# A change to a kernel

A Trainium2 kernel in raw Bass. Each change is traced through the code before it is run; then its result is given, and at the end why.

## The kernel

This version passes the check below. Parts that the changes do not touch are left out, as marked.

~~~python
import math
from contextlib import ExitStack
import concourse.bass as bass
from concourse import mybir
ALU = mybir.AluOpType
ACT = mybir.ActivationFunctionType
AX = mybir.AxisListType
F32 = mybir.dt.float32
I32 = mybir.dt.int32
U32 = mybir.dt.uint32
ds = bass.ds
P = 128
# ... lines 13 to 15 left out
NST = 64
TOK = HID + 1
# ... lines 18 to 21 left out
class Steps:
    def __init__(self, eng, sem, per_unit=0):
        self.eng, self.sem, self.per = eng, sem, per_unit
        self.base, self.before, self.n = 0, 0, 0
    def begin(self):
        self.before, self.n = self.base + self.n, 0
    def unit(self, u):
        self.base, self.n = self.before + u * self.per, 0
    def end(self):
        assert self.n == self.per, (self.sem, self.n, self.per)
    def after(self, units):
        self.base, self.n = self.before + units * self.per, 0
    def __call__(self, ins):
        ins.then_inc(self.sem, 1)
        self.n += 1
        return self.base + self.n
    def wait(self):
        self.eng.wait_ge(self.sem, self.base + self.n)
# ... lines 40 to 78 left out
def tokenizer(nc, mem, io, loads, sem, sb, pb):
# ... lines 80 to 108 left out
    (loaded, x_in, vst, pst, chain, g_re, g_im, g_sb, g_ps, w16, powers16, powers_v, powers_p, powers_a, u_re, u_im,
     u_act, q_block, k_ps, k_sb, t_ps, t_sb, begun, cls_in, fetched, eye, emptied) = (sem("tk_" + n) for n in (
# ... lines 111 to 122 left out
    with nc.Block() as block:
        @block.sync
        def _(sp):
# ... lines 126 to 135 left out
            for dst, src in loads:
                sp.dma_start(dst, src).then_inc(fetched, 16)
# ... lines 138 to 179 left out
        def _(pool):
# ... lines 181 to 187 left out
            nc.gpsimd.affine_select(out=mem["eye8"][:, :, :], in_=mem["eye8"][:, :, :], compare_op=ALU.not_equal,
                                    fill=1.0, base=0, pattern=[[1, BATCH], [-1, BATCH]], channel_multiplier=0
# ... lines 190 to 214 left out
            for m, j in ((1, 1), (2, 2), (4, 3)):
# ... lines 216 to 218 left out
                for q, (u, v, op) in enumerate(((wr, wi, ALU.subtract), (wi, wr, ALU.add))):
# ... lines 220 to 239 left out
            def block_im(k, p, first):
                s.unit(k)
                if not first:
# ... lines 243 to 260 left out
        def _(dve):
# ... lines 262 to 334 left out
            def block_re(k, p, first):
                s.unit(k)
                if not first:
# ... lines 338 to 359 left out
        def _(pe):
            def products(k, p, first):
# ... lines 362 to 364 left out
                if not first:
# ... lines 366 to 369 left out
                for i in range(HB // 2):
                    for r in range(2):
                        for j in range(2):
                            for q in range(2):
                                rows = slice(q * NST, (q + 1) * NST)
                                outs = slice((2 * j + q) * NB, (2 * j + q + 1) * NB)
                                last = nc.tensor.matmul(ps[outs, p, i * n:(i + 1) * n],
                                                        QB[rows, p, r, j * HB // 2 + i, :],
                                                        U[rows, p, r, j * HB // 2 + i, :],
# ... lines 379 to 416 left out
        src, r, b = src[:, t, :], rstd[:, t:t + 1], nmr[:, t:t + 1]
    else:
        src, r, b = src[:, ds(t, 1), :], rstd[:, ds(t, 1)], nmr[:, ds(t, 1)]
    return nc.scalar.activation(out, src, ACT.Identity, bias=b, scale=r)
# ... lines 421 to 423 left out
        src, m, r = h[:, t, :], mv[:, t, 0:1], rstd[:, t:t + 1]
    else:
        src, m, r = h[:, ds(t, 1), :], mv[:, ds(t, 1), 0], rstd[:, ds(t, 1)]
# ... lines 427 to 445 left out
def banded_attention(nc, mem, w, loads, sem, sb, pb):
# ... lines 447 to 457 left out
    S = sb("ba_s", [P, 2, 2, TOK])
# ... lines 459 to 480 left out
    z = {n: sem("ba_" + n) for n in names}
    FIRST, REST = (slice(0, 2), slice(CLS, TILES)), (slice(2, CLS),)
    with nc.Block() as block:
        @block.sync
        def _(sp):
            for dst, src in loads:
                sp.dma_start(dst, src).then_inc(z["fetched"], 16)
# ... lines 488 to 525 left out
        def _(act):
# ... lines 527 to 552 left out
            def body(u, p, first, more):
# ... lines 554 to 556 left out
                if not first:
# ... lines 558 to 560 left out
                if not first:
# ... lines 562 to 590 left out
        def _(dve):
# ... lines 592 to 638 left out
            def body(u, p, first, more):
                s.base, s.n = s.before + (0 if first else (BAND + FINISH) * u - FINISH), 0
# ... lines 641 to 644 left out
                if not first:
# ... lines 646 to 651 left out
                if not first:
                    add(u - 1, 1 - p)
                assert s.n == BAND + (0 if first else FINISH)
# ... lines 655 to 663 left out
            s.base, s.n = s.before + (BAND + FINISH) * BATCH - FINISH, 0
# ... lines 665 to 693 left out
        def _(pe):
# ... lines 695 to 796 left out
            def body(u, p, first, more):
# ... lines 798 to 801 left out
                if not first:
                    turn_probs(u - 1, 1 - p)
                turn(u + 1)
                if not first:
# ... lines 806 to 808 left out
                if not first:
                    turn_out(u - 1)
                values(u + 1, 1 - p)
                if not first:
# ... lines 813 to 849 left out
def split_product(nc, out, lhs, rhs, start, stop):
    for i, (a, b) in enumerate(((0, 0), (0, 1), (1, 0))):
# ... lines 852 to 856 left out
NT = (2 * BATCH * TOK + NE * (P - 1)) // P
# ... lines 858 to 862 left out
def routed_experts(nc, mem, w, d, loads, sem, sb, pb):
    h, ident = mem["h"], mem["ident"]
    LOW, TAKEN = -3.0e38, -3.2e38
# ... lines 866 to 869 left out
    top = sb("ex_top", [P, TILES, 8])
    rep = sb("ex_rep", [P, TILES, 8])
# ... lines 872 to 876 left out
    before = sb("ex_before", [P, P])
# ... lines 878 to 888 left out
    base = sb("ex_base", [P, NE])
# ... lines 890 to 925 left out
    z = {n: sem("ex_" + n, n in ("scattered", "scattered_first")) for n in names}
    x_in = [sem("ex_x_in%d" % b) for b in range(XBUFS)]
    y_out = [sem("ex_y_out%d" % b) for b in range(3)]
    def rows_of(t):
        return BATCH if t == CLS else P
    with nc.Block() as block:
        @block.sync
        def _(sp):
            for dst, src in loads:
                sp.dma_start(dst, src).then_inc(z["fetched"], 16)
            sp.wait_ge(z["owned"], 1)
            rows = [None] * NT
            def load(t):
                if t == FULL:
                    sp.wait_ge(z["owned"], 2)
                rows[t] = nc.sync.value_load(row_i[0:1, t:t + 1], min_val=0, max_val=(ROW_TILES - 1) * P)
# ... lines 942 to 947 left out
                sp.dma_start(xin[:, t % XBUFS, :], x_rows[ds(rows[t], P), :]).then_inc(x_in[t % XBUFS], 16)
# ... lines 949 to 959 left out
        def _(pool):
# ... lines 961 to 966 left out
            s(g.affine_select(out=before[:, :], in_=before[:, :], compare_op=ALU.is_ge, fill=0.0, base=-1,
                              pattern=[[1, P]], channel_multiplier=-1))
            s(g.affine_select(out=valid[:, CLS:TILES], in_=valid[:, CLS:TILES], compare_op=ALU.is_ge, fill=0.0,
                              base=BATCH - 1, pattern=[[0, 1]], channel_multiplier=-1))
            s(g.iota(nth[:, :], [[1, NT]], base=0, channel_multiplier=0, allow_small_or_imprecise_dtypes=True))
            s(g.iota(base[:, :], [[REGION * P, NE]], base=1, channel_multiplier=0, allow_small_or_imprecise_dtypes=True))
            s(g.iota(region[:, :], [[REGION, NE]], base=0, channel_multiplier=0, allow_small_or_imprecise_dtypes=True))
# ... lines 974 to 1023 left out
        def _(dve):
# ... lines 1025 to 1027 left out
            s(nc.vector.memset(rep[:, :, 2:8], LOW))
# ... lines 1029 to 1035 left out
            def choose(g):
# ... lines 1037 to 1041 left out
                for t in range(lo, hi):
                    s(nc.vector.max(out=top[:, t, :], in_=lg[:, t, :]))
                s.wait()
                s(nc.vector.tensor_copy(rep[:, lo:hi, 0:2], top[:, lo:hi, 0:2]))
                s.wait()
                for t in range(lo, hi):
                    s(nc.vector.match_replace(out=lr[:, t, :], in_to_replace=rep[:, t, :], in_values=lg[:, t, :],
                                              imm_value=TAKEN))
# ... lines 1050 to 1058 left out
            def place_rows(g):
                lo, hi = GROUPS[g]
                dve.wait_ge(z["rank_ps"], g + 1)
                s(tt(place[:, lo:hi, :], rank[:, lo:hi, :], bc(base[:, :], 1, hi - lo), ALU.add))
# ... lines 1063 to 1138 left out
            def differences():
                s(tt(wt[:, :, :], lg[:, :, 0:NE], top[:, :, 0:1].broadcast_to([P, TILES, NE]), ALU.subtract))
                s.wait()
                dve.sem_inc(z["d_ready"], 1)
            def packing():
                s(stt(delta[:, :], cum[:, 0:NE], float(P), base[:, :], ALU.mult, ALU.subtract))
                s(stt(jump[:, :], ahead[:, :], -float(FULL), cum[:, 0:NE], ALU.add, ALU.add))
                s(stt(limit[:, :], used[:, :], float(P), base[:, :], ALU.mult, ALU.add))
# ... lines 1147 to 1237 left out
        def _(pe):
            mm = nc.tensor.matmul
            def turn(u):
# ... lines 1241 to 1243 left out
                rows, tiles = (BATCH, 1) if u == BATCH else (P, 2)
                for t in range(tiles):
                    for k in range(KC):
                        last = nc.tensor.transpose(ps[:, XB + u % 2, k * 2 * P + t * P:k * 2 * P + t * P + rows],
                                                   xn[0:rows, 2 * u + t, k * P:(k + 1) * P],
                                                   ident[0:rows, 0:rows])
                last.then_inc(z["x_ps"], 1)
            def gate(u):
                pe.wait_ge(z["xs_ready"], u + 1)
                g = next(g for g, (lo, hi) in enumerate(GROUPS) if lo <= 2 * u < hi)
# ... lines 1254 to 1330 left out
def fused_attention(nc, mem, w, d, loads, sem, sb, pb):
    ident, zt, h = mem["ident"], mem["z"], mem["h"]
    pos_i, share, y_rows = mem["pos_i"], mem["share"], d["y_rows"]
    NH, DH, R, KEEP, FILL = 16, 16, 64, 51, 5
    ROUNDS = -(-KEEP // 8)
    LAST = KEEP - 8 * (ROUNDS - 1)
# ... lines 1337 to 1359 left out
    v = sb("fa_v", [P, 2, 2, NH, STRIP])
    v2 = sb("fa_v2", [P, 2, 2, SEQ])
    vc8 = sb("fa_vc8", [BATCH, 2 * SEQ])
    vcb = sb("fa_vcb", [NH, 2, SEQ])
    v2c = sb("fa_v2c", [P, 2, SEQ])
    vblk = sb("fa_vblk", [P, 2, NH, STRIP])
    nm = sb("fa_nm", [P, 2, NH])
    nms = sb("fa_nms", [P, 2, 2, 2, NH // 2])
    mT = sb("fa_mT", [NH, 2, SEQ])
    nmc = sb("fa_nmc", [NH, 1])
    pc = sb("fa_pc", [NH, TOK])
    pcT = sb("fa_pcT", [P, 2, 2, NH])
    eT = sb("fa_eT", [P, 8, 2 * SEQ])
    e0T = sb("fa_e0T", [P, 2, TOK])
    cx = sb("fa_cx", [P, 2, QUADS, TOKP])
    sm = sb("fa_sm", [P, 33])
    rs = sb("fa_rs", [P, 33])
    rsb = sb("fa_rsb", [P, QUADS, TOKP])
    ccT = sb("fa_ccT", [P, QUADS, BATCH])
    E2 = sb("fa_e2", [P, 2, W5])
    WK = sb("fa_wk", [P, 2, W5])
    s2row = sb("fa_s2row", [1, TOK])
    nm2 = sb("fa_nm2", [P, 2])
# ... lines 1383 to 1390 stand in the diff
    wT = sb("fa_wT", [P, 2, 2 * P])
    wTc = sb("fa_wTc", [P, 2 * P])
    wcm = sb("fa_wcm", [P, 2, BATCH, BATCH])
    d8 = sb("fa_d8", [BATCH, BATCH])
    sg = sb("fa_sg", [P, 2])
    sbo = sb("fa_sbo", [P, SEQ])
    dm = sb("fa_dm", [P, KC, NH])
    got = sb("fa_got", [P, 2, 2, SEQ])
    late = got[0:BATCH].rearrange("p t a n -> p (t a n)")
    E2c, WKc, s2c = late[:, 0:W5], late[:, W5:2 * W5], late[:, 2 * W5:2 * W5 + TOK]
    at = sb("fa_at", [P, 2, 2], U32)
    bs, av, dev = sb("fa_bs", [P, 2, 6]), sb("fa_av", [P, 2, 2]), sb("fa_dev", [P, 2, 2])
    v2all = qs[:, 0, 0:BATCH * 2 * SEQ].bitcast(F32).rearrange(
        "p (b c n) -> p b c n", b=BATCH, c=2)
    ps = pb("fa_ps", [P, 8, 512])
    SB, ST, CB, FB = 0, 4, 6, 7
    names = ("norm_ready", "pst", "vst", "vtop", "vfin", "ast", "sig_ready", "w_ready", "wo_ready", "sbo_ps", "sbo_ready", "const_ready",
             "xnc_ready", "xct_ps", "xct_sb", "vc_ps", "vc_ready", "vc_out", "vc_in", "v2c_in", "xn_ready", "zb_ready", "x_ps", "x_taken",
             "q_ps", "q_taken", "k_ps", "k_taken", "qh_ready", "kh_ready", "ql_ready", "kl_ready", "blk_ready", "vblk_ready",
             "q_out", "k_out", "q_in", "k_in", "q2_ps", "q2_taken", "v_ps", "va_taken", "v2_taken", "v2_out", "cq_ps", "mc_ready",
             "pc_ready", "s2row_ready", "s2row_out", "s_ps", "max_done", "nmh_ready", "nms_ready", "mt_ps", "mt_taken", "m_in", "pt_ps",
             "pt_taken", "s2_ps", "m2_ready", "e2_ready", "wk_done", "wk_ready", "wt_ps", "wt_taken", "wc_ps", "wc_taken", "ck_ps",
             "e0_ready", "st_ps", "e_ready", "quad_ps", "cx_taken", "sm_out", "sm_in", "rs_ready", "rs_out",
             "rsb_in", "cn_ready", "cc_ready", "proj_ps", "z_added", "fetched", "s2c_in", "m2c_ready", "e2c_ready", "wkc_ready",
# ... lines 1415 to 1421 stand in the diff
    HEADS_AT = {10: (0, 1), 11: (2, 3), 12: (4, 5), 13: (6, 7), 14: (8, 9), 15: (10, 11), 16: (12, 13), 17: (14, 15)}
    MAXES_AT = {11: (0, 1), 12: (2, 3), 13: (4, 5), 14: (6, 7), 15: (8, 9), 16: (10, 11), 17: (12, 13, 14, 15)}
    def bank(j):
        return SB + 2 * ((j + 1) % 2 if j < 10 else j % 2)
    def staged(eng, body):
        body(0, 0, True, True, True, True)
        with eng.Fori(0, 2) as i:
            body(2 * i + 1, 1, False, True, True, True)
            body(2 * i + 2, 0, False, True, True, True)
        for u in range(5, BATCH):
            body(u, u % 2, False, u + 1 < BATCH, u + 2 < BATCH, False)
    def slots(strips):
        return strips[:, :, 0:LONG].rearrange("r p (h n) -> r p h n", h=NH)
    def head(j, lo, n):
        return slice(j * TOK + lo, j * TOK + lo + n)
    def group(g):
        return slice(8 * g, 8 * g + 8)
    with nc.Block() as block:
        @block.sync
        def _(sp):
            def class_row(u):
                return d["fa_vc"][u:u + 1, :] if isinstance(u, int) else d["fa_vc"][ds(u, 1), :]
            def class_values(u, p):
# ... lines 1445 to 1455 left out
            def strips_out(u, p, part, a, ready, out, read):
# ... lines 1457 to 1459 left out
                src, dst = (qhl, khl)[part], d["fa_qk"][part, p, a]
                for c in range(KC):
                    sp.dma_start(dst[:, 8 * c:8 * c + 8, :].rearrange("d h n -> h d n"), src[:, a, c, :]).then_inc(z[out], 16)
# ... lines 1463 to 1485 left out
            def values_out(u, p):
                sp.wait_ge(z["v2_taken"], 2 * u + 2)
                dst = d["fa_v2"][u] if isinstance(u, int) else d["fa_v2"][ds(u, 1)].rearrange("o p c n -> (o p) c n")
                sp.dma_start(dst, v2[:, p]).then_inc(z["v2_out"], 16)
# ... lines 1490 to 1542 left out
            for dst, src in loads:
                sp.dma_start(dst, src).then_inc(z["fetched"], 16)
# ... lines 1545 to 1562 left out
        def _(pool):
# ... lines 1564 to 1571 left out
            def routed_rows(u):
# ... lines 1573 to 1576 left out
                pool.sem_inc(z["pool_go"], 1)
# ... lines 1578 to 1580 left out
            def deviations(u):
# ... lines 1582 to 1585 left out
                pool.sem_inc(z["pool_go"], 1)
# ... lines 1587 to 1592 left out
                pool.sem_inc(z["pool_go"], 1)
# ... lines 1594 to 1610 left out
            step(g.tensor_scalar(w["o"][:, :, :], w["o"][:, :, :], sg[:, 0:1], None, ALU.mult))
# ... lines 1612 to 1614 left out
            step(g.affine_select(out=dm[:, :, :], in_=dm[:, :, :], compare_op=ALU.is_ge, fill=0.0, base=0,
                                 pattern=[[128, KC], [-16, NH]], channel_multiplier=1))
            step(g.affine_select(out=dm[:, :, :], in_=dm[:, :, :], compare_op=ALU.is_ge, fill=0.0, base=15,
                                 pattern=[[-128, KC], [16, NH]], channel_multiplier=-1))
            def base(u):
# ... lines 1620 to 1623 left out
                pool.wait_ge(z["qh_ready"], u + 1)
                g.tensor_tensor(qhl[:, 1], qf[:, p], qhl[:, 0], ALU.subtract).then_inc(z["ql_ready"], 1)
                pool.wait_ge(z["kh_ready"], u + 1)
                g.tensor_tensor(khl[:, 1], kf[:, :, :], khl[:, 0], ALU.subtract).then_inc(z["kl_ready"], 1)
            def class_blocks(u, p):
                if not isinstance(u, int) or u:
                    pool.wait_ge(z["cq_ps"], u)
                    pool.wait_ge(z["ck_ps"], u)
                pool.wait_ge(z["q_taken"], KC * (u + 1))
                pool.wait_ge(z["k_taken"], KC * (u + 1))
                g.tensor_tensor(qblk[:, :, :], qf[:, p, :, 0:1].broadcast_to([P, KC, NH]), dm[:, :, :], ALU.mult
                                ).then_inc(z["blk_ready"], 1)
                g.tensor_tensor(kblk[:, :, :], kf[:, :, 0:1].broadcast_to([P, KC, NH]), dm[:, :, :], ALU.mult
                                ).then_inc(z["blk_ready"], 1)
            def class_values(u, p):
                pool.wait_ge(z["vc_in"], 16 * (u + 1))
                if not isinstance(u, int) or u >= 2:
                    pool.wait_ge(z["quad_ps"], QUADS * (u - 1))
                g.tensor_tensor(vblk[0:NH, p, :, 0:DH], vcb[:, p, :].rearrange("k (h d) -> k h d", h=NH),
                                bc(ident[0:NH, 0:NH], 2, DH), ALU.mult).then_inc(z["vblk_ready"], 1)
            def shared_context(u, p):
                pool.wait_ge(z["rsb_in"], 64 * (u + 1))
                g.tensor_tensor(cx[:, p, :, 0:TOK], cx[:, p, :, 0:TOK], rsb[:, :, 0:TOK], ALU.mult
# ... lines 1647 to 1657 stand in the diff
                                ).then_inc(z["nms_ready"], 1)
            def body(u, p, first, more, two, three):
                if more:
                    base(u + 1)
                    low_parts(u + 1, 1 - p)
# ... lines 1663 to 1672 stand in the diff
                    routed_rows(u + 3)
                if more:
                    low_maxima(u + 1, 0)
                    low_maxima(u + 1, 1)
            low_parts(0, 0)
            class_blocks(0, 0)
            pool.wait_ge(z["sbo_ready"], 1)
            base(0)
            pool.wait_ge(z["xnc_ready"], 1)
            step(g.memset(zt[:, CLS, :], 0.0))
            step(g.tensor_tensor(zt[0:BATCH, CLS, :], xnc[0:BATCH, :], sbo[0:BATCH, :], ALU.add))
            step(g.memset(vblk[:, :, :, :], 0.0))
            step(g.tensor_copy(vblk[0:NH, 0, :, DH], ident[0:NH, 0:NH]))
            step(g.tensor_copy(vblk[0:NH, 1, :, DH], ident[0:NH, 0:NH]))
            deviations(1)
            routed_rows(2)
            low_maxima(0, 0)
            low_maxima(0, 1)
            class_values(0, 0)
            staged(pool, body)
            shared_context(BATCH - 1, 1)
        @block.scalar
        def _(act):
            cp = nc.scalar.activation
            cp(sg[:, 1:2], w["lam"][:, :], ACT.Exp, scale=-1.0).then_inc(z["ast"], 1)
            act.wait_ge(z["normc_ready"], 1)
            normalised(nc, mem, h, CLS, xnc[:, :]).then_inc(z["xnc_ready"], 1)
            def rows(u):
# ... lines 1701 to 1752 left out
                cp(e0T[0:NH, p, SEQ:TOK], pc[:, 0:1], ACT.Copy).then_inc(z["e0_ready"], 1)
            def turned_class_probs(u, p):
                act.wait_ge(z["pt_ps"], u + 1)
                cp(pcT[:, p, :, :], ps[:, FB, 0:2 * NH].rearrange("p (c h) -> p c h", c=2), ACT.Copy
                   ).then_inc(z["pt_taken"], 1)
            def turned_maxima(u, k):
                act.wait_ge(z["mt_ps"], 2 * u + k + 1)
                if not isinstance(u, int) or u:
                    act.wait_ge(z["m_in"], 16 * (2 * u + k - 1))
                cp(mT[:, k, :], ps[0:NH, FB, 0:SEQ], ACT.Copy).then_inc(z["mt_taken"], 1)
            def class_keys(u, p):
                act.wait_ge(z["ck_ps"], u + 1)
                cp(e0T[0:NH, p, 0:SEQ], ps[0:NH, FB, 0:SEQ], ACT.Exp).then_inc(z["e0_ready"], 1)
            def probs(u, j):
                act.wait_ge(z["st_ps"], N * u + j + 1)
                if not (isinstance(u, int) and u == 0 and j < 8):
                    act.wait_ge(z["quad_ps"], QUADS * u + j // 4 - 1)
                cp(eT[:, j % 8, :], ps[:, ST + j % 2, :], ACT.Exp).then_inc(z["e_ready"], 1)
            def take_quad(u, p, c):
                act.wait_ge(z["quad_ps"], QUADS * u + c + 1)
                if c == 0 and (not isinstance(u, int) or u >= 2):
                    act.wait_ge(z["proj_ps"], u - 1)
                    act.wait_ge(z["cc_ready"], u - 1)
# ... lines 1776 to 1782 stand in the diff
                              accum_out=sums2[:, t:t + 1])
                last.then_inc(z["e2_ready"], 1)
            def class_row_probs():
                act.wait_ge(z["m2c_ready"], 1)
                cp(E2c[:, 0:TOK], s2c[:, :], ACT.Exp, bias=nm2c[:, 0:1], accum_out=sums2c[:, 0:1]
                   ).then_inc(z["e2c_ready"], 1)
            def turned_weights(u):
                act.wait_ge(z["wt_ps"], u + 1)
                if not isinstance(u, int) or u:
                    act.wait_ge(z["proj_ps"], u)
                cp(wT[:, :, :], ps[:, FB, :].rearrange("p (c q) -> p c q", c=2), ACT.Copy).then_inc(z["wt_taken"], 1)
            def turned_class_weights(u):
                act.wait_ge(z["wc_ps"], u + 1)
                cp(wTc[0:1, :], ps[0:1, FB, 0:2 * P], ACT.Copy).then_inc(z["wc_taken"], 1)
            def body(u, p, first, more, two, three):
                probs(u, 0)
                if more:
                    queries(u + 1, 1 - p)
                    keys(u + 1)
                probs(u, 1)
                turned_maxima(u, 1)
                probs(u, 2)
# ... lines 1805 to 1835 left out
                if two:
                    rows(u + 2)
# ... lines 1838 to 1842 left out
                if two:
                    turned_rows(u + 2)
            act.wait_ge(z["xct_ps"], 1)
            cp(xTc[:, :, :], ps[:, CB, 0:KC * BATCH].rearrange("p (k b) -> p k b", k=KC), ACT.Copy
               ).then_inc(z["xct_sb"], 1)
            rows(0)
            act.wait_ge(z["xct_sb"], 1)
            turned_rows(0)
            act.wait_ge(z["w_ready"], 1)
            queries(0, 0)
            keys(0)
            sparse_operands(0)
            values(0, 0, 0)
            values(0, 0, 1)
            act.wait_ge(z["const_ready"], 1)
            class_probs(0, 0)
            turned_class_probs(0, 0)
            rows(1)
            sparse_probs(0)
            turned_maxima(0, 0)
            turned_rows(1)
            staged(act, body)
        @block.vector
# ... lines 1866 to 1872 stand in the diff
            s(nc.vector.memset(k2[R:P, :], 0.0))
            s(nc.vector.memset(v2c[:, :, :], 0.0))
            s(nc.vector.memset(wTc[:, :], 0.0))
            s(nc.vector.memset(e0T[:, :, :], 0.0))
            s.wait()
            dve.sem_inc(z["const_ready"], 1)
            s(nc.vector.memset(ks[ROWS:P, :, :].bitcast(F32), 1.0))
            dve.wait_ge(z["ast"], 1)
            s(ts(sg[:, 0:1], sg[:, 1:2], 1.0, None, ALU.add))
            s.wait()
            s(nc.vector.reciprocal(sg[:, 0:1], sg[:, 0:1]))
            s.wait()
            s(ts(sg[:, 1:2], sg[:, 0:1], -1.0, 1.0, ALU.mult, ALU.add))
            s.wait()
            dve.sem_inc(z["sig_ready"], 1)
            def mix_class():
                rows = slice(0, BATCH)
                dve.wait_ge(z["got_c"], 32)
                for a in range(2):
                    s(stt(h[rows, CLS, :], xn[rows, a, :], share[rows, a, CLS:TILES], h[rows, CLS, :], ALU.mult, ALU.add))
                    s.wait()
                s(nc.vector.bn_stats(mem["bn"][:, CLS, :], h[:, CLS, :]))
                s.wait()
                nc.vector.bn_aggr(mem["mv"][:, CLS, :], mem["bn"][:, CLS, :]).then_inc(z["mixed"], 1)
            def mix(u, part):
# ... lines 1898 to 1900 left out
                elif part == 2:
# ... lines 1902 to 1904 left out
                    dve.sem_inc(z["dve_go"], 1)
                    for t in range(2):
                        mx(nc.vector.bn_stats(bs[:, t, :], h[:, ds(2 * u + t, 1), :]))
                    return
                mx.wait()
                if part == 3:
                    dve.sem_inc(z["dve_go"], 1)
                    for t in range(2):
                        last = nc.vector.bn_aggr(av[:, t, :], bs[:, t, :])
                    last.then_inc(z["mixed"], 1)
                    mx.end()
                    return
                for t in range(2):
                    tile = ds(2 * u + t, 1)
                    mx(stt(h[:, tile, :], got[:, t, part, :].unsqueeze(1), share[:, part, tile], h[:, tile, :], ALU.mult,
                           ALU.add))
            def mix_all(u):
                for part in range(4):
                    mix(u, part)
            mx = Steps(dve, z["vcomb"], 6)
            mix_class()
            mix_all(0)
            s(nc.vector.memset(v[:, :, :, :, DH:STRIP], 0.0))
            s(nc.vector.memset(qs[ROWS:P, :, :].bitcast(F32), 0.0))
            s.wait()
            s(nc.vector.memset(v[:, :, :, :, DH:DH + 1], 1.0))
# ... lines 1931 to 1937 stand in the diff
                    dve.wait_ge(z["q_out"], 64 * u)
                dve.wait_ge(z["q_taken"], KC * (u + 1))
                high_part(nc.vector, qhl[:, 0], qf[:, p]).then_inc(z["qh_ready"], 1)
            def high_keys(u):
                if not isinstance(u, int) or u:
                    dve.wait_ge(z["k_out"], 64 * u)
                dve.wait_ge(z["k_taken"], KC * (u + 1))
                high_part(nc.vector, khl[:, 0], kf[:, :, :]).then_inc(z["kh_ready"], 1)
            def values(u, p, t):
                if t == 0 and (not isinstance(u, int) or u >= 2):
                    dve.wait_ge(z["proj_ps"], u - 1)
                    dve.wait_ge(z["v2_out"], 16 * (u - 1))
                dve.wait_ge(z["va_taken"], 2 * u + t + 1)
                tt(v2[:, p, t, :], ps[:, FB, SEQ:2 * SEQ], w["bv2"][:, :], ALU.add).then_inc(z["v2_taken"], 1)
            def class_max(u):
                if not isinstance(u, int) or u:
                    dve.wait_ge(z["pc_ready"], u)
                dve.wait_ge(z["cq_ps"], u + 1)
                nc.vector.tensor_reduce(nmc[:, :], ps[0:NH, SB, 0:TOK], AX.X, ALU.max, negate=True
                                        ).then_inc(z["mc_ready"], 1)
            def head_max(u, j):
                if j == 0 and (not isinstance(u, int) or u):
                    dve.wait_ge(z["ck_ps"], u)
                    dve.wait_ge(z["nms_ready"], 2 * u)
                dve.wait_ge(z["s_ps"], N * u + j + 1)
                b = bank(j)
                nc.vector.tensor_reduce(nm[:, :, j], ps[:, b:b + 2, 0:TOK], AX.X, ALU.max, negate=True
                                        ).then_inc(z["max_done"], 1)
            def high_maxima(u, k):
                if not isinstance(u, int) or u:
                    dve.wait_ge(z["mt_ps"], 2 * u + k - 1)
                dve.wait_ge(z["max_done"], N * u + 8 * k + 8)
                high_part(nc.vector, nms[:, :, k, 0], nm[:, :, group(k)]).then_inc(z["nmh_ready"], 1)
            def sparse_max(u):
                dve.wait_ge(z["s2_ps"], u + 1)
                if not isinstance(u, int) or u:
# ... lines 1974 to 1991 stand in the diff
                s(nc.vector.tensor_reduce(keptv, dst, AX.X, ALU.add))
                s.wait()
                s(stt(keptv, total, 1e-9, keptv, ALU.mult, ALU.add))
                s.wait()
                s(nc.vector.reciprocal(keptv, keptv))
# ... lines 1997 to 2011 stand in the diff
                if not isinstance(u, int) or u:
                    dve.wait_ge(z["rs_out"], 16 * u)
                nc.vector.reciprocal(rs[:, :], sm[:, :]).then_inc(z["rs_ready"], 1)
            def add_attention(u):
                dve.wait_ge(z["proj_ps"], u + 1)
                dve.wait_ge(z["zb_ready"], u + 1)
                tt(zt[:, ds(2 * u, 2), :], zt[:, ds(2 * u, 2), :], ps[:, FB, :].rearrange("p (t d) -> p t d", t=2),
                   ALU.add).then_inc(z["z_added"], 1)
            def statistics(u):
                dve.wait_ge(z["z_added"], u + 1)
                for t in range(2):
                    nc.vector.bn_stats(mem["bn"][:, ds(2 * u + t, 1), :], zt[:, ds(2 * u + t, 1), :]
                                       ).then_inc(z["vfin"], 1)
            def class_row_max():
                s(nc.vector.memset(E2c[:, TOK:W5], -1.0))
                dve.wait_ge(z["s2c_in"], 16)
                s(nc.vector.tensor_reduce(nm2c[:, :], s2c[:, :], AX.X, ALU.max, negate=True))
                s.wait()
                dve.sem_inc(z["m2c_ready"], 1)
            def class_row_weights():
# ... lines 2032 to 2038 stand in the diff
                dve.sem_inc(z["wkc_ready"], 1)
                s(ts(d8[:, :], ident[B8, B8], WKc[:, 0:1], None, ALU.mult))
                dve.wait_ge(z["wct_ps"], 1)
                for c in range(2):
                    s(tt(wcm[:, c], bc(ps[:, SB, c * BATCH:(c + 1) * BATCH], 1, BATCH), mem["eye8"][:, :, :], ALU.mult))
                s.wait()
# ... lines 2045 to 2051 stand in the diff
                    if sl == 1 and more:
                        high_queries(u + 1, 1 - p)
                    if sl == 1 and two:
                        mix(u + 2, 1)
                    if sl == 1 and more:
                        high_keys(u + 1)
                    if sl in (5, 6) and two:
                        mix(u + 2, sl - 3)
                    if sl == 6 and not first:
                        add_attention(u - 1)
                    if sl == 7 and not first:
                        statistics(u - 1)
                    if sl == 8 and more:
                        class_max(u + 1)
                    elif sl == 8:
                        class_row_max()
                    if sl in (8, 9) and more:
                        values(u + 1, 1 - p, sl - 8)
                    if more:
                        for j in MAXES_AT.get(sl, ()):
                            head_max(u + 1, j)
                            if j % 8 == 7:
                                high_maxima(u + 1, j // 8)
# ... lines 2075 to 2084 stand in the diff
                st.end()
            high_queries(0, 0)
            high_keys(0)
            mix_all(1)
            dve.wait_ge(z["sbo_ps"], 1)
            s(stt(sbo[:, :], w["bo"][:, :], sg[:, 0:1], ps[:, ST + 1, 0:SEQ], ALU.mult, ALU.add))
            s.wait()
            dve.sem_inc(z["sbo_ready"], 1)
            dve.wait_ge(z["vc_ps"], 1)
            nc.vector.tensor_copy(vc8[:, 0:SEQ], ps[0:BATCH, ST, 0:SEQ]).then_inc(z["vc_ready"], 1)
            tt(vc8[:, SEQ:2 * SEQ], ps[0:BATCH, ST, SEQ:2 * SEQ], w["bv2"][0:BATCH, :], ALU.add
               ).then_inc(z["vc_ready"], 1)
            values(0, 0, 0)
            values(0, 0, 1)
            class_max(0)
            for j in range(N):
                head_max(0, j)
                if j % 8 == 7:
                    high_maxima(0, j // 8)
                if j == 9:
                    sparse_max(0)
            staged(dve, body)
            dve.wait_ge(z["vfin"], 2 * BATCH - 2)
# ... lines 2108 to 2118 left out
        def _(pe):
# ... lines 2120 to 2251 left out
            def turn_weights(u, more):
                pe.wait_ge(z["wk_ready"], 2 * u + 2)
# ... lines 2254 to 2257 left out
                for c in range(2):
                    for t in range(2):
                        last = nc.tensor.transpose(ps[:, FB, (c * 2 + t) * P:(c * 2 + t + 1) * P],
                                                   WK[:, t, 1 + c * P:1 + (c + 1) * P], ident[:, :])
                last.then_inc(z["wt_ps"], 1)
            def turn_class_weights(u):
                pe.wait_ge(z["wt_taken"], u + 1)
                for t in range(2):
                    last = nc.tensor.transpose(ps[0:1, FB, t * P:(t + 1) * P], WK[:, t, 0:1], ident[:, :])
                last.then_inc(z["wc_ps"], 1)
            def project(u, p, done=False):
# ... lines 2269 to 2275 left out
                for t in range(2):
                    dst, cols = ps[:, FB, t * SEQ:(t + 1) * SEQ], slice(t * P, (t + 1) * P)
                    for k in range(2):
                        mm(dst, wT[:, k, cols], v2[:, p, k, :], start=(k == 0), stop=False)
                    mm(dst, wTc[:, cols], v2c[:, p, :], start=False, stop=False)
                    if done and t == 0:
                        pe.wait_ge(z["cn_ready"], u + 1)
                    for c in range(QUADS):
                        last = mm(dst, cx[:, p, c, cols], w["o"][:, c, :], start=False, stop=(c == QUADS - 1))
                last.then_inc(z["proj_ps"], 1)
            def class_rows():
                pe.wait_ge(z["wkc_ready"], 1)
                for c in range(2):
                    last = nc.tensor.transpose(ps[:, SB, c * BATCH:(c + 1) * BATCH], WKc[:, 1 + c * P:1 + (c + 1) * P],
# ... lines 2290 to 2297 left out
            def body(u, p, first, more, two, three):
                for sl in range(SLOTS):
# ... lines 2300 to 2312 left out
                    if sl == 5 and not first:
# ... lines 2314 to 2370 left out
def feed_forward(nc, mem, w, weights, own, loads, sem, sb, pb):
# ... lines 2372 to 2378 left out
    st = sb("ff_st", [P, 2, 6])
# ... lines 2380 to 2389 left out
    names = ("norm_ready", "xn_ready", "x_ps", "xt_ready", "xb_ready", "hid_ps", "hid_ready", "y_ps", "ag_ready",
             "dev_ready", "hb_ready", "h_done", "vst", "pst", "y_read", "fetched", "own_in", "columns_in", "f1_in", "f2_in", "w_scaled", "w_rounded", "dve_go", "pool_go")
    z = {n: sem("ff_" + n) for n in names}
# ... lines 2393 to 2400 left out
    with nc.Block() as block:
        @block.sync
        def _(sp):
            sp.dma_start(*own[-1]).then_inc(z["columns_in"], 16)
            for name, (dst, src) in zip(("f1_in", "f2_in"), weights):
                sp.dma_start(dst, src).then_inc(z[name], 16)
            for dst, src in own[:-1]:
                sp.dma_start(dst, src).then_inc(z["own_in"], 16)
            for dst, src in loads:
                sp.dma_start(dst, src).then_inc(z["fetched"], 16)
# ... lines 2411 to 2413 left out
        def _(pool):
# ... lines 2415 to 2435 left out
            def body(u, p):
                s.base, s.n = s.before + 3 * u + ROUNDED * parts_before(u), 0
# ... lines 2438 to 2444 left out
                pool.sem_inc(z["pool_go"], 1)
# ... lines 2446 to 2464 left out
        def _(act):
# ... lines 2466 to 2481 left out
            def body(u, p, first, more):
# ... lines 2483 to 2498 left out
        def _(dve):
# ... lines 2500 to 2511 left out
            def sums(u, p):
# ... lines 2513 to 2518 left out
                s(nc.vector.bn_stats(st[:, p, :], y))
                s.wait()
                dve.sem_inc(z["dve_go"], 1)
                s(nc.vector.bn_aggr(ag[:, p, :], st[:, p, :]))
                s.wait()
                dve.sem_inc(z["ag_ready"], 1)
            def body(u, p, first, more):
                s.base = s.before + (0 if first else u * 6 - 3)
                if not first:
                    s.base += SCALED * parts_before(u)
                s.n = 0
                if has_part(u):
                    dve.wait_ge(z["fetched"], 16 * len(loads))
                    if not first:
# ... lines 2533 to 2536 left out
                if not first:
# ... lines 2538 to 2541 left out
            s.base, s.n = s.before + 6 * TILES - 3 + SCALED * PARTS, 0
# ... lines 2543 to 2546 left out
        def _(pe):
# ... lines 2548 to 2566 left out
            def body(u, p, first, more):
# ... lines 2568 to 2589 left out
    s(nc.vector.tensor_reduce(sc, src, AX.X, ALU.max, apply_absolute_value=True))
# ... lines 2591 to 2611 left out
def quantised_ffn(nc, mem, w, out, sem, sb, pb):
# ... lines 2613 to 2639 left out
    names = ("norm_ready", "xn_ready", "vst", "pst", "wt_ps", "wt_act", "wt_dve", "xg_ready", "xq_ready", "x_ps",
             "xt_ready", "gate_ps", "up_ps", "sl_ready", "hid_done", "hg_ready", "hq_ready", "ht_ps", "ht_ready",
             "y_ps", "h_done", "stored", "pool_go", "dve_go")
    z = {n: sem("qf_" + n) for n in names}
# ... lines 2644 to 2666 left out
        src = bank.rearrange("p (c r) -> p c r", c=2)
# ... lines 2668 to 2670 left out
    with nc.Block() as block:
# ... lines 2672 to 2681 left out
        def _(pool):
# ... lines 2683 to 2688 left out
            def rows(u, p):
# ... lines 2690 to 2694 left out
            def body(u, p):
                s.base, s.n = s.before + 2 * ROUNDED * u - ROUNDED * without_rows(u), 0
                if more(u, 2):
                    rows(u + 2, p)
# ... lines 2699 to 2703 left out
            rows(0, 0)
            rows(1, 1)
# ... lines 2706 to 2708 left out
        def _(act):
# ... lines 2710 to 2718 left out
            for j in range(9):
                if j % 2 == 0:
                    act.wait_ge(z["wt_ps"], j + 1)
                    for dst, src in turned_weights(j):
                        last = cp(dst, src, ACT.Copy)
                    last.then_inc(z["wt_act"], 1)
            def rows(u):
# ... lines 2726 to 2739 left out
            def body(u, p):
# ... lines 2741 to 2747 left out
                if more(u):
                    rows(u + 1)
                if more(u, 3):
                    centred(u + 3, 1 - p)
            rows(0)
# ... lines 2753 to 2757 left out
        def _(dve):
            tt, ts = nc.vector.tensor_tensor, nc.vector.tensor_scalar
            s = Steps(dve, z["vst"])
            for j in range(9):
                if j % 2:
                    dve.wait_ge(z["wt_ps"], j + 1)
                    for dst, src in turned_weights(j):
                        last = nc.vector.tensor_copy(dst, src)
                    last.then_inc(z["wt_dve"], 1)
            def grid(src, t, m, top, sc, iv):
                s(nc.vector.tensor_reduce(top, src, AX.X, ALU.max, apply_absolute_value=True))
                s.wait()
                s(ts(sc, top, 1.0 / 6.0, 1e-12, ALU.mult, ALU.max))
# ... lines 2771 to 2779 left out
            def rows(u, p):
# ... lines 2781 to 2790 left out
            def body(u, p):
                s.base, s.n = s.before + (STEPS * u - 2 if started(u, 2) else (STEPS - 1) * u), 0
                s.base -= GRID * without_rows(u)
                if more(u, 2):
                    dve.wait_ge(z["xq_ready"], u + 1)
                    rows(u + 2, p)
# ... lines 2797 to 2808 left out
            rows(0, 0)
            rows(1, 1)
            s.begin()
            tiles(dve, body)
            s.base, s.n = s.before + STEPS * TILES - 2 - 2 * GRID, 0
# ... lines 2814 to 2816 left out
        def _(pe):
# ... lines 2818 to 2821 left out
            for j in range(9):
                if j >= 7:
                    pe.wait_ge(z["wt_dve" if j % 2 == 0 else "wt_act"], 1)
                for a in range(2):
                    for b in range(2):
                        dst = ps[:, 1 + j % 7, (a * 2 + b) * P:(a * 2 + b + 1) * P]
                        if j < 6:
                            src = gu[:, j // 3, 2 * (j % 3) + b, a * P:(a + 1) * P]
                        else:
# ... lines 2831 to 2833 left out
                            dst = dst[0:n]
                        last = nc.tensor.transpose(dst, src, ident[:, :])
# ... lines 2836 to 2885 left out
def vision_tower(nc, d, out):
    with ExitStack() as top:
        stages = []
        def stage(build, *args):
            ctx, mine = ExitStack(), []
            def sem(name, lasting=False):
                mine.append((top if lasting else ctx).enter_context(nc.semaphore(name)))
                return mine[-1]
            mem["spent"] = stages[-1][0] if stages else []
            with ExitStack() as space:
                build(nc, mem, *args, sem, *allocators(space))
# ... lines 2897 to 2902 left out
        keep, _ = allocators(top)
        mem = {"h": keep("h", [P, TILES, SEQ]), "ident": keep("ident", [P, P]),
               "mv": keep("mv", [P, TILES, 2]), "bn": keep("bn", [P, TILES, 6]),
               "rstd": keep("rstd", [P, TILES]), "mhalf": keep("mhalf", [P, TILES]),
               "eye8": keep("eye8", [P, BATCH, BATCH]), "nmr": keep("nmr", [P, TILES]),
               "pos_i": keep("pos_i", [P, 2, TILES], U32), "share": keep("share", [P, 2, TILES])}
        wf = {"qk": keep("wf_qk", [P, KC, 2 * SEQ]), "qk2": keep("wf_qk2", [P, KC, P]),
              "v": keep("wf_v", [P, KC, 2 * SEQ]), "o": keep("wf_o", [P, 4, SEQ]),
              "bqk": keep("wf_bqk", [P, 2 * KC]), "bq2": keep("wf_bq2", [64, 2]), "bv2": keep("wf_bv2", [P, SEQ]),
              "bvs": keep("wf_bvs", [P, 4]),
              "bo": keep("wf_bo", [P, SEQ]), "lam": keep("wf_lam", [P, 1])}
# ... lines 2914 to 2922 left out
        with ExitStack() as first:
            early, _ = allocators(first)
# ... lines 2925 to 2933 left out
            with ExitStack() as held:
# ... lines 2935 to 2937 left out
                for e in range(NE):
                    for j, n in enumerate(("W1", "W3", "W2")):
# ... lines 2940 to 3027 left out
~~~

## The check

Each version is built for the chip and then run in the instruction-level simulator with its race detector on. The run must end, and the outputs must be finite and agree with the reference within bounds. A version can fail by a data race, a semaphore race, a deadlock, NaN or inf, wrong values, a read of memory that it has not written, or a refusal by the build. The simulator fills memory that was never written with NaN and refuses most reads of bytes that still belong to an earlier tile.

## Change 1, to the kernel above

~~~diff
--- before.py
+++ after.py
@@ -1383,8 +1383,8 @@
     nm2c = sb("fa_nm2c", [BATCH, 1])
     sums2 = sb("fa_sums2", [P, 2])
     sums2c = sb("fa_sums2c", [BATCH, 1])
-    top = sb("fa_top", [P, 8])
-    rep = sb("fa_rep", [P, 8])
+    top = sb("fa_top", [P, 2, 8])
+    rep = sb("fa_rep", [P, 2, 8])
     kept = sb("fa_kept", [P, 2])
     r2 = sb("fa_r2", [P, 2])
     r2c = sb("fa_r2c", [BATCH, 1])
@@ -1415,7 +1415,7 @@
              "wct_ps", "wcm_ready", "v2_in", "yc_ps", "dve_go", "pool_go", "pe_go",
              "at_ready", "got_c", "got_in", "vcomb", "mixed", "pnorm", "normc_ready")
     z = {n: sem("fa_" + n, n in ("got_c", "got_in")) for n in names}
-    ROUNDS_AT = {0: 2, 2: 2, 3: 2, 4: 2, 5: 2, 6: 1, 7: 2, 8: 1}
+    ROUNDS_AT = {0: 1, 2: 1, 3: 1, 4: 1, 5: 1, 7: 1, 8: 1}
     SLOTS = 18
     TURNED_AT = {0: (0,), 1: (1,), 2: (2, 3), 3: (4,), 4: (5,), 5: (6,), 6: (7, 8), 7: (9,), 8: (10,), 9: (11,), 10: (12,),
                  11: (13,), 12: (14,), 13: (15,)}
@@ -1647,11 +1647,12 @@
                                 ).then_inc(z["cn_ready"], 1)
                 pool.wait_ge(z["cn_ready"], u + 1)
                 g.tensor_copy(ccT[:, :, ds(u, 1)], cx[:, p, :, SEQ:TOK]).then_inc(z["cc_ready"], 1)
-            def share_weights(u, t):
-                pool.wait_ge(z["wk_done"], 2 * u + t + 1)
-                pool.sem_inc(z["pool_go"], 1)
-                g.tensor_scalar(WK[:, t, 0:TOK], WK[:, t, 0:TOK], r2[:, t:t + 1], None, ALU.mult
-                                ).then_inc(z["wk_ready"], 1)
+            def share_weights(u):
+                pool.wait_ge(z["wk_done"], u + 1)
+                for t in range(2):
+                    pool.sem_inc(z["pool_go"], 1)
+                    g.tensor_scalar(WK[:, t, 0:TOK], WK[:, t, 0:TOK], r2[:, t:t + 1], None, ALU.mult
+                                    ).then_inc(z["wk_ready"], 1)
             def low_maxima(u, k):
                 pool.wait_ge(z["nmh_ready"], 2 * u + k + 1)
                 g.tensor_tensor(nms[:, :, k, 1], nm[:, :, group(k)], nms[:, :, k, 0], ALU.subtract
@@ -1663,10 +1664,9 @@
                     class_blocks(u + 1, 1 - p)
                 if not first:
                     shared_context(u - 1, 1 - p)
-                share_weights(u, 0)
                 if more:
                     class_values(u + 1, 1 - p)
-                share_weights(u, 1)
+                share_weights(u)
                 if two:
                     deviations(u + 2)
                 if three:
@@ -1776,7 +1776,7 @@
                 cp(cx[:, p, c, 0:TOK], ps[:, CB, 0:TOK], ACT.Copy).then_inc(z["cx_taken"], 1)
             def sparse_probs(u):
                 if not isinstance(u, int) or u:
-                    act.wait_ge(z["wk_done"], 2 * u)
+                    act.wait_ge(z["wk_done"], u)
                 act.wait_ge(z["m2_ready"], u + 1)
                 for t in range(2):
                     last = cp(E2[:, t, 0:TOK], ps[:, SB + 2 + t, 0:TOK], ACT.Exp, bias=nm2[:, t:t + 1],
@@ -1866,7 +1866,7 @@
         def _(dve):
             tt, ts, stt = nc.vector.tensor_tensor, nc.vector.tensor_scalar, nc.vector.scalar_tensor_tensor
             s = Steps(dve, z["vst"])
-            s(nc.vector.memset(rep[:, LAST:8], -1.0))
+            s(nc.vector.memset(rep[:, :, LAST:8], -1.0))
             s(nc.vector.memset(E2[:, :, TOK:W5], -1.0))
             s(nc.vector.memset(cx[:, :, :, TOK:TOKP], 1.0))
             s(nc.vector.memset(q2[R:P, :], 0.0))
@@ -1931,7 +1931,7 @@
             s(nc.vector.memset(ks[0:ROWS, :, LONG:LONG + 1].bitcast(F32), 0.0))
             s.wait()
             dve.sem_inc(z["const_ready"], 1)
-            TOP_STEPS = 2 * (2 * ROUNDS + 1) + 2 * 5
+            TOP_STEPS = 2 * (2 * ROUNDS + 1) + 5
             st = Steps(dve, z["vtop"], TOP_STEPS)
             def high_queries(u, p):
                 if not isinstance(u, int) or u:
@@ -1974,18 +1974,23 @@
                     dve.wait_ge(z["e2_ready"], u)
                 nc.vector.tensor_reduce(nm2[:, :], ps[:, SB + 2:SB + 4, 0:TOK], AX.X, ALU.max, negate=True
                                         ).then_inc(z["m2_ready"], 1)
-            def keep_round(s, r, src, dst, tp, rp):
-                dve.sem_inc(z["dve_go"], 1)
-                s(nc.vector.max(out=tp, in_=src if r == 0 else dst))
-                s.wait()
+            def keep_round(s, r, rows):
+                n = len(rows)
+                for src, dst, tp, rp in rows:
+                    if r:
+                        dve.wait_ge(s.sem, s.base + s.n - n + 1)
+                    dve.sem_inc(z["dve_go"], 1)
+                    s(nc.vector.max(out=tp, in_=src if r == 0 else dst))
                 if r == ROUNDS - 1:
-                    s(nc.vector.tensor_copy(rp[:, 0:LAST], tp[:, 0:LAST]))
-                    s.wait()
-                    tp = rp
-                dve.sem_inc(z["dve_go"], 1)
-                s(nc.vector.match_replace(out=dst, in_to_replace=tp, in_values=src if r == 0 else dst,
-                                          imm_value=-2.0))
-                s.wait()
+                    for src, dst, tp, rp in rows:
+                        dve.wait_ge(s.sem, s.base + s.n - n + 1)
+                        dve.sem_inc(z["dve_go"], 1)
+                        s(nc.vector.tensor_copy(rp[:, 0:LAST], tp[:, 0:LAST]))
+                for src, dst, tp, rp in rows:
+                    dve.wait_ge(s.sem, s.base + s.n - n + 1)
+                    dve.sem_inc(z["dve_go"], 1)
+                    s(nc.vector.match_replace(out=dst, in_to_replace=rp if r == ROUNDS - 1 else tp,
+                                              in_values=src if r == 0 else dst, imm_value=-2.0))
             def kept_weights(s, src, dst, total, keptv, rv, om):
                 s(stt(dst, dst, -1.5, src, ALU.is_lt, ALU.mult))
                 s.wait()
@@ -1997,15 +2002,15 @@
                 s.wait()
                 s(ts(rv, keptv, om, None, ALU.mult))
                 s.wait()
-            def keep(u, t, r):
-                if t == 0 and r == 0:
+            def keep(u, r):
+                if r == 0:
                     dve.wait_ge(z["e2_ready"], u + 1)
                     if not isinstance(u, int) or u:
                         dve.wait_ge(z["wc_ps"], u)
-                keep_round(st, r, E2[:, t, :], WK[:, t, :], top[:, :], rep[:, :])
-            def keep_weights(u, t):
-                kept_weights(st, E2[:, t, 0:TOK], WK[:, t, 0:TOK], sums2[:, t:t + 1], kept[:, t:t + 1], r2[:, t:t + 1],
-                             sg[:, 1:2])
+                keep_round(st, r, [(E2[:, t, :], WK[:, t, :], top[:, t, :], rep[:, t, :]) for t in range(2)])
+            def keep_weights(u):
+                st.wait()
+                kept_weights(st, E2[:, :, 0:TOK], WK[:, :, 0:TOK], sums2[:, :], kept[:, :], r2[:, :], sg[:, 1:2])
                 dve.sem_inc(z["wk_done"], 1)
             def shares(u):
                 dve.wait_ge(z["sm_in"], 16 * (u + 1))
@@ -2032,7 +2037,8 @@
                 dve.wait_ge(z["e2c_ready"], 1)
                 B8 = slice(0, BATCH)
                 for r in range(ROUNDS):
-                    keep_round(s, r, E2c[:, :], WKc[:, :], top[B8, :], rep[B8, :])
+                    keep_round(s, r, [(E2c[:, :], WKc[:, :], top[B8, 0, :], rep[B8, 0, :])])
+                s.wait()
                 kept_weights(s, E2c[:, 0:TOK], WKc[:, 0:TOK], sums2c[:, 0:1], kept[B8, 0:1], r2c[:, 0:1], sg[B8, 1:2])
                 s(ts(WKc[:, 0:TOK], WKc[:, 0:TOK], r2c[:, 0:1], None, ALU.mult))
                 s.wait()
@@ -2045,7 +2051,7 @@
                 dve.sem_inc(z["wcm_ready"], 1)
             def body(u, p, first, more, two, three):
                 st.unit(u)
-                rounds = iter([(t, r) for t in range(2) for r in range(ROUNDS)])
+                rounds = iter(range(ROUNDS))
                 for sl in range(SLOTS):
                     if sl == 1 and two:
                         mix(u + 2, 0)
@@ -2075,10 +2081,10 @@
                             if j == 9:
                                 sparse_max(u + 1)
                     for _ in range(ROUNDS_AT.get(sl, 0)):
-                        t, r = next(rounds)
-                        keep(u, t, r)
+                        r = next(rounds)
+                        keep(u, r)
                         if r == ROUNDS - 1:
-                            keep_weights(u, t)
+                            keep_weights(u)
                 if not more:
                     class_row_weights()
                 shares(u)
~~~

### Trace

1. Hunks in order.
 - `top`, `rep`: [P,8] to [P,2,8], 32 bytes more per partition each.
 - `ROUNDS_AT`: 14 entries' worth of rounds cut to one per slot for slots 0, 2, 3, 4, 5, 7, 8.
 - Pool `share_weights(u)`: one `wk_done` wait, two multiplies on WK/r2, two `wk_ready` increments.
 - Pool `body`: share of row tile 0 moves behind `class_values`.
 - Scalar `sparse_probs`: `wk_done` threshold 2u becomes u.
 - `rep` memset gains a dimension.
 - `TOP_STEPS`: `2 * (2 * ROUNDS + 1) + 5`.
 - `keep_round`: takes a list of rows, with lagging waits on the step semaphore.
 - `keep`/`keep_weights`: handle both tiles at once; one `wk_done` increment.
 - Class row: list of one, and an added `s.wait()`.
 - DVE `body`: iterator over `range(ROUNDS)`.

2. Counts. KEEP=51 gives `ROUNDS` = 7 and `LAST` = 51-48 = 3. `ROUNDS_AT` now sums to 7, so `next(rounds)` is called exactly seven times and r=6 falls in slot 8. Steps per unit: each round has 2 max and 2 match_replace, 28 in all; the last round adds 2 copies, giving 30; `kept_weights` has stt, reduce, stt, reciprocal, ts, giving 35. `TOP_STEPS` = 2*15+5 = 35, so `st.end()` holds and unit u starts at 35u.

3. Are the lagging waits of round 0 enough? Let B = 35u, n=2. `max` on t=0 makes B+1 and on t=1 makes B+2; neither waits on the other, and they touch `top[:,0,:]` and `top[:,1,:]`. The first match_replace waits `s.base + s.n - n + 1` = B+2-2+1 = B+1, the t=0 max. It makes B+3. The second waits B+3-1 = B+2, the t=1 max, and makes B+4. Each read of `top` is behind its writer.

4. Round 1, a middle trip: max t=0 waits B+4-1 = B+3, the replace that wrote `WK[:,0,:]` and read `top[:,0,:]`; so both the read of `dst` and the overwrite of `top` are covered. It makes B+5. Max t=1 waits B+4 and makes B+6. Replace t=0 waits B+5, t=1 waits B+6. The in-place replace is also behind the max that read the same WK. Round 1 closes with eight steps done.

5. Last round, r=6: entry n=24. Max t=0 waits B+23, makes 25; t=1 waits 24, makes 26. Copy t=0 waits 25, makes 27; copy t=1 waits 26, makes 28. Replace t=0 waits 27, its copy into `rep[:,0,0:3]`; t=1 waits 28. They make 29 and 30. `keep_weights` then does `st.wait()` at B+30 before the first stt reads both WK tiles. No unguarded read remains.

6. Can a lagging wait be met by the wrong increment? At the wait for B+1 the increments for B+1 and B+2 can both be outstanding. Both are attached to VectorE instructions, and the Trainium skill (PSUM page) states that ScalarE, VectorE and GpSimdE queues are strict FIFO, while engine-attached updates fire on completion. So value B+1 denotes the older instruction, and `vtop` has no other printed incrementer. The intervening `mix`, `values` and `head_max` calls use other semaphores. This closes as ordered.

7. Is the -1 padding still right? `memset(rep[:, :, LAST:8], -1.0)` writes entries 3..7 of both tiles, and the DVE waits before `const_ready`. `E2[:, :, TOK:W5]` holds five -1 fillers, and the last replace consumes three real values plus five fillers per tile. The class row uses `rep[B8, 0, :]`, whose entries 3..7 are still -1.0 and whose first three are rewritten. Written before read under the new shape.

8. Are the merged `kept_weights` operands legal and equal? stt takes `WK[:, :, 0:TOK]` and `E2[:, :, 0:TOK]`, both [P,2,TOK] in tensors of the same shape. `tensor_reduce(keptv, dst, AX.X, ALU.add)` reduces the last axis, giving [P,2] in `kept`, the form `head_max` also uses with a two-row input. `sums2[:, :]` is [P,2] and `kept` [P,2], so stt of total and keptv matches elementwise. `sg[:, 1:2]` is a per-partition scalar common to both tiles. All inputs start at partition 0, so no cross-quadrant VectorE case from the skill's Vector page arises. Each step is followed by a wait. The values equal the former per-tile results.

9. `wk_done`. It is incremented once per unit after the last `s.wait()` of `kept_weights`. Pool waits `u + 1`, which means unit u is done. ScalarE's `sparse_probs(u)` waits u, meaning unit u-1 has finished reading E2 and `sums2`; correct against the overwrite of E2. Any other `wk_done` wait on left-out lines cannot be seen; the printed transpose path waits `wk_ready` at `2 * u + 2`, which still gets two increments per unit.

10. Reuse of WK and r2 at the next unit. `keep(u, 0)` waits `wc_ps` at u before any max or replace. `turn_class_weights(u-1)` increments it after `wt_taken`, which follows `turn_weights(u-1)` and its wait for both `wk_ready` increments. Hence Pool has finished reading r2 and writing WK, and TensorE has read WK before the first replace. Both tiles' round-0 replaces sit behind that same wait.

11. Does the Pool reorder make a cycle? `class_values(u+1)` waits `vc_in` and, from unit 2, `quad_ps` at `QUADS * u`, which are the quads of units up to u-1. The old order already placed it before `share_weights(u, 1)`, and the only printed TensorE consumer needs both `wk_ready` counts. Delaying tile 0's share therefore leaves that consumer's release point where it was. On the DVE, the last round remains in slot 8, and round 0 in slot 0 still waits only for `e2_ready` and `wc_ps`. No new edge closes a cycle.

12. Do loop expressions survive? Inside `staged`, `s.base` is 35 times a loop expression plus an integer; `s.base + s.n - n + 1` subtracts an integer, a form already seen in `u - 1` with symbolic u. Class row: n=1 gives `s.base + s.n`, so it waits on everything before it, as formerly. The added `s.wait()` closes the final replace before `kept_weights`. `E2c` fillers are completed by the wait in `class_row_max`.

13. The spacer increments. Each wait in `keep_round` is followed by `dve.sem_inc(z["dve_go"], 1)` ahead of max, copy and match_replace. The Pool loop likewise keeps one `pool_go` increment before each multiply. Nothing printed waits on either count. The extra increments for copies, two per unit, change only a value; `vtop` formerly reached 40*8 = 320, so counts beyond 256 are not new here. Space growth is 64 bytes, and the total cannot be formed from the printed lines.

14. Weighing: no fault found. The riskiest new access is the match_replace reading `top[:, 0, :]` with a second max still in flight; it closes on `dve.wait_ge(s.sem, s.base + s.n - n + 1)` with in-order VectorE increments. The residual risk is in unseen lines that might use `wk_done`. The forecast is that the version passes.

Verdict before the run: it passes the check (chance of passing: 88 in 100).

### Result

The version passed the check. It also gave the right result on a Trainium2 chip.

## Why change 1 passed

A near version failed with a data race:

~~~text
RaceCondition: Single-core race (core 0)
READ(fa_wk) without proper synchronization with prior op WRITE(fa_wk) which is DVE instruction #679, but this READ is only synchronized with DVE instructions through #678.
Prior Instruction I-8940 : DVE MatchReplace wait:S[fa_vtop]>=6 out=[dt.float32@fa_wk_set+262:[[524, 128], [1, 262]]] in=[dt.float32@fa_top_set+8:[[16, 128], [1, 8]], dt.float32@fa_wk_set+262:[[524, 128], [1, 262]]] imm_value=-2.0  update:S[fa_vtop]++1
Current Instruction I-8945 : DVE Max out=[dt.float32@fa_top_set+8:[[16, 128], [1, 8]]] in=[dt.float32@fa_wk_set+262:[[524, 128], [1, 262]]]  update:S[fa_vtop]++1
~~~

From that version to this one:

~~~diff
--- before.py
+++ after.py
@@ -1976,16 +1976,18 @@
                                         ).then_inc(z["m2_ready"], 1)
             def keep_round(s, r, rows):
+                n = len(rows)
                 for src, dst, tp, rp in rows:
+                    if r:
+                        dve.wait_ge(s.sem, s.base + s.n - n + 1)
                     dve.sem_inc(z["dve_go"], 1)
-                    found = s(nc.vector.max(out=tp, in_=src if r == 0 else dst))
-                first = found - len(rows)
+                    s(nc.vector.max(out=tp, in_=src if r == 0 else dst))
                 if r == ROUNDS - 1:
-                    for i, (src, dst, tp, rp) in enumerate(rows):
-                        dve.wait_ge(s.sem, first + i + 1)
-                        found = s(nc.vector.tensor_copy(rp[:, 0:LAST], tp[:, 0:LAST]))
-                    first = found - len(rows)
-                for i, (src, dst, tp, rp) in enumerate(rows):
+                    for src, dst, tp, rp in rows:
+                        dve.wait_ge(s.sem, s.base + s.n - n + 1)
+                        dve.sem_inc(z["dve_go"], 1)
+                        s(nc.vector.tensor_copy(rp[:, 0:LAST], tp[:, 0:LAST]))
+                for src, dst, tp, rp in rows:
+                    dve.wait_ge(s.sem, s.base + s.n - n + 1)
                     dve.sem_inc(z["dve_go"], 1)
-                    dve.wait_ge(s.sem, first + i + 1)
                     s(nc.vector.match_replace(out=dst, in_to_replace=rp if r == ROUNDS - 1 else tp,
                                               in_values=src if r == 0 else dst, imm_value=-2.0))
@@ -2006,6 +2008,4 @@
                     if not isinstance(u, int) or u:
                         dve.wait_ge(z["wc_ps"], u)
-                else:
-                    dve.wait_ge(st.sem, st.base + st.n - 1)
                 keep_round(st, r, [(E2[:, t, :], WK[:, t, :], top[:, t, :], rep[:, t, :]) for t in range(2)])
             def keep_weights(u):
@@ -2038,5 +2038,4 @@
                 B8 = slice(0, BATCH)
                 for r in range(ROUNDS):
-                    s.wait()
                     keep_round(s, r, [(E2c[:, :], WKc[:, :], top[B8, 0, :], rep[B8, 0, :])])
                 s.wait()
~~~

The easiest place to break was the turn of a round. `max` for tile 1 reads `WK[:, 1, :]`, which the previous round's `match_replace` wrote. With both tiles in one list, two replaces are outstanding at once.

At the turn of a round the near version waited only once, in `keep`: `dve.wait_ge(st.sem, st.base + st.n - 1)`. In unit 0, rounds 0 and 1 raise `fa_vtop` to 8. That wait asks for 7, which is tile 0's replace. The message names the pair: I-8940, MatchReplace on `fa_wk` at +262 (tile 1), waits for 6, so it is round 1's and its increment makes 8. I-8945 is the `Max` reading the same bytes, ordered only through #678 while the writer is #679.

The passing version puts the wait inside the loop under `if r:`: `dve.wait_ge(s.sem, s.base + s.n - n + 1)`. Tile 0's max waits for 8-2+1 = 7. Tile 1's waits for 9-2+1 = 8, the missing count.

The rule is the message's, and the Trainium skill's Vector page agrees that the DRAIN does not make a same-engine read-after-write safe. That page also says one intervening DVE op removed staleness, and tile 0's max stands between. Whether the near version misreads on a chip is therefore open (not run).

The trace in hindsight. The forecast was right. Step 4 decided it: "Max t=1 waits B+4" recounts as 5-2+1 = 4, the replace of `WK[:,1,:]`, which the near version's wait at the same turn (4-1 = 3) did not ask for; the message shows the same gap one round later. Step 14 ranked a different access as riskiest, the replace reading `top`; the near run shows the WK read was the tighter place, already closed in step 4.

Step 6 drew completion order from the skill's strict FIFO queues, an inference the run accepted. Step 7's five E2 fillers rest on an unprinted `W5`; the message's row of 262 fits if `TOK` is 257. Step 13's 40*8 rests on an unprinted `BATCH`. The pass settles step 9's doubt about unseen `wk_done` waits for this test.

To carry over. when two in-place chains on one engine are interleaved, recount the semaphore value each instruction needs for its own tile; one wait per round sized for the first tile leaves the second tile's last write unordered unless another wait or a drain between them covers it.
